# A change to a kernel

A Trainium2 kernel in raw Bass. Each change is traced through the code before it is run; then its result is given, and at the end why.

## The inputs

The reference program's inputs, by name, type and shape:

~~~text
x: float32 [6250, 256]
src: int32 [106250]
dst: int32 [106250]
L0_gnn_W1: float32 [256, 256]
L0_gnn_b1: float32 [256]
L0_gnn_W2: float32 [256, 256]
L0_gnn_b2: float32 [256]
L0_mix_W_qkv: float32 [256, 384]
L0_mix_W_out: float32 [128, 256]
L0_mix_b_out: float32 [256]
L0_ffn_W1: float32 [256, 1024]
L0_ffn_b1: float32 [1024]
L0_ffn_Wg: float32 [1024, 8]
L0_ffn_bg: float32 [8]
L0_ffn_Wd: float32 [8, 1024, 256]
L0_ffn_bd: float32 [8, 256]
L1_gnn_W_self: float32 [256, 256]
L1_gnn_W_neigh: float32 [256, 256]
L1_gnn_b: float32 [256]
L1_mix_w_qkv: float32 [256, 768]
L1_mix_b_qkv: float32 [768]
L1_mix_norm_g: float32 [256]
L1_mix_norm_b: float32 [256]
L1_mix_w_fc1: float32 [256, 768]
L1_mix_b_fc1: float32 [768]
L1_mix_w_fc2: float32 [768, 256]
L1_mix_b_fc2: float32 [256]
L1_ffn_sW1: float32 [256, 256]
L1_ffn_sb1: float32 [256]
L1_ffn_sW2: float32 [256, 128]
L1_ffn_sb2: float32 [128]
L1_ffn_sW3: float32 [128, 256]
L1_ffn_sb3: float32 [256]
L1_ffn_eW1: float32 [4, 256, 128]
L1_ffn_eb1: float32 [4, 128]
L1_ffn_eW2: float32 [4, 128, 64]
L1_ffn_eb2: float32 [4, 64]
L1_ffn_eW3: float32 [4, 64, 256]
L1_ffn_eb3: float32 [4, 256]
L1_ffn_gW: float32 [256, 4]
L1_ffn_gb: float32 [4]
~~~

## The kernel

This version passes the check below. Parts that the changes do not touch are left out, as marked.

~~~python
from contextlib import ExitStack
import concourse.bass as bass
from concourse import mybir
F32 = mybir.dt.float32
BF16 = mybir.dt.bfloat16
I32 = mybir.dt.int32
ALU = mybir.AluOpType
ACT = mybir.ActivationFunctionType
AX = mybir.AxisListType
P = 128
N = 6250
D = 256
E = 106250
T = -(-N // P)
LAST = N - (T - 1) * P
CH = -(-E // P)
CHR = 896
KC = CHR // P
PAD_DST = 8191
RING = 16
VIS = -(-(CH + T - 1) // RING) * RING
VI = VIS // RING
VC = CHR // P
# ... lines 24 to 29 stand in the diff
    def __init__(self, eng, sem, per=0):
        self.eng, self.sem, self.per, self.base, self.k = eng, sem, per, 0, 0
    def tile(self, t):
        assert self.k in (0, self.per)
        self.base, self.k = t * self.per, 0
        return self
    def __call__(self, ins):
        self.k += 1
        ins.then_inc(self.sem, 1)
        self.eng.wait_ge(self.sem, self.base + self.k)
class Step:
    def __init__(self, sem, depth=2):
        self.sem, self.depth = sem, depth
    def after(self, t):
# ... lines 44 to 60 stand in the diff
        def sb(name, shape, dt=F32):
            return ctx.enter_context(nc.sbuf_tensor(name, shape, dt))
        stage_sems = []
        def sem(name, keep=False):
            s = nc.alloc_semaphore(name=name)
            if not keep:
                stage_sems.append(s)
            return s
# ... lines 69 to 72 left out
        def dram(name, shape, dt=F32):
            return nc.dram_tensor(name, shape, dt, kind="Internal").ap()
        XN = sb("XN", [P, T * D])
        AR = sb("AR", [P, T * D + T * (D + 1)])
        ACC = AR[:, 0:T * D]
        KV = AR[:, T * D:T * (2 * D + 1)].rearrange("p (t c) -> p t c", c=D + 1)
        KVf = AR[:, T * D:T * (2 * D + 1)]
        R = AR[:, T * D:2 * T * D]
        WD = AR[:, 0:NE * HC * D]
        rows = sb("rows", [P, RING * D])
        wreg = sb("wreg", [P, 3600])
        work = sb("work", [P, 2048])
        mring = sb("mring", [P, 4 * P])
        idx_stage = sb("idx_stage", [P, RING], I32)
        src_idx = sb("src_idx", [P, CHR], I32)
        dst_rel = sb("dst_rel", [P, CHR])
        acc_at = sb("acc_at", [1, CHR], I32)
        ident = sb("ident", [P, P])
        iota = sb("iota", [P, P])
        bias_rows = sb("bias_rows", [P, 2 * D])
        stats = sb("stats", [P, 6])
        mv = sb("mv", [P, T, 6])
        rstd = sb("rstd", [P, T])
        nmr = sb("nmr", [P, T])
        dinv = sb("dinv", [P, T])
        invdeg = sb("invdeg", [P, T])
        deg = sb("deg", [P, T])
        newton = sb("newton", [P, 2 * T])
        gate = sb("gate", [P, T * NE])
        gtmp = sb("gtmp", [P, T * NE])
        gsml = sb("gsml", [P, 2 * T])
        ps = [ctx.enter_context(nc.psum_tensor(f"ps{b}", [P, 512], F32)) for b in range(8)]
# ... lines 105 to 111 stand in the diff
        s_m = sem("s_m", keep=True)
        s_st = sem("s_st", keep=True)
        s_go = sem("s_go", keep=True)
        s_g = [sem(f"s_g{u}", keep=True) for u in range(RING)]
        def bc(ap, parts=P):
            return ap.partition_broadcast(parts)
        def rsqrt(v, link, x, y, t, n):
            yi, ti = y.bitcast(I32), t.bitcast(I32)
            link(v.tensor_scalar(ti, x.bitcast(I32), 1, None, ALU.logical_shift_right))
            link(v.tensor_scalar(yi, ti, -1.0, MAGIC, ALU.mult, ALU.add))
            for _ in range(4):
                link(v.tensor_tensor(t, y, y, ALU.mult))
                link(v.tensor_tensor(t, t, x, ALU.mult))
                link(v.tensor_scalar(t, t, -0.5, 1.5, ALU.mult, ALU.add))
                link(v.tensor_tensor(y, y, t, ALU.mult))
        def row_stats(v, x, s_chain):
            with v.Fori(0, T) as i:
                v.bn_stats(mv[:, bass.ds(i, 1), :].rearrange("p t c -> p (t c)"), x[:, bass.ds(i * D, D)]).then_inc(s_chain, 1)
            v.wait_ge(s_chain, T)
        def norm_factors(v, link, var=newton[:, T:2 * T], tmp=newton[:, 0:T]):
# ... lines 132 to 146 left out
        ones = KVf[:, 7000:7000 + P]
# ... lines 148 to 151 left out
        with nc.Block() as block:
            s_x, s_e, s_sp, s_cst, s_iota = (sem(n) for n in ("x_in", "e_in", "e_pad", "consts", "iotas"))
            s_ef, s_et, s_oh, s_hm, s_dg = (sem(n) for n in ("ef", "et", "oh", "hm", "dg"))
            s_ds, s_tot, s_cv, s_vr, s_vf, s_vt = (sem(n) for n in ("ds", "tot", "cv", "vr", "vf", "vt"))
            s_at, s_ad, s_v0, s_lnf, s_xn, s_ve, s_sl = (sem(n) for n in ("at", "ad", "v0", "lnf", "xn0", "ve", "sl"))
# ... lines 157 to 181 left out
            def _(g):
# ... lines 183 to 190 left out
                g.affine_select(out=ident[:, :], in_=ident[:, :], compare_op=ALU.not_equal, fill=1.0, base=0,
                                pattern=[[-1, P]], channel_multiplier=1).then_inc(s_cst, 1)
# ... lines 193 to 197 left out
                for k in range(VC):
                    for a, pad in enumerate((src_pad, dst_pad)):
                        g.indirect_dma_start(out=e_i[:, a, k, :], out_offset=None, in_=pad,
                                             in_offset=bass.IndirectOffsetOnAxis(ap=newton[:, k:k + 1].bitcast(I32), axis=0)
                                             ).then_inc(s_vr, 16)
            @block.scalar
            def _(a):
                a.wait_ge(s_lnf, 1)
                with a.Fori(0, T) as i:
                    x = XN[:, bass.ds(i * D, D)]
                    a.activation(x, x, ACT.Identity, bias=nmr[:, bass.ds(i, 1)], scale=rstd[:, bass.ds(i, 1)]).then_inc(s_xn, 1)
# ... lines 209 to 233 left out
            def _(v):
# ... lines 235 to 268 left out
                tot, end, first, last, cnt, vend, dlt, junk = c
# ... lines 270 to 311 left out
        def col(t):
            return bass.ds(t * D, D)
        xrow = [work[:, b * D:(b + 1) * D] for b in range(2)]
        xT = [work[:, (2 + b) * D:(3 + b) * D] for b in range(2)]
        small = work[:, 1024:2048]
        bias_ps = ps[7]
        def load_bias(sp, dst, src, s):
            sp.dma_start(dst, src.partition_broadcast(P)).then_inc(s, 16)
        def start(eng, *steps):
            for step in steps:
                eng.sem_inc(step.sem, step.depth)
        def steps(prefix, names):
            return [Step(sem(prefix + n)) for n in names.split()]
# ... lines 325 to 335 left out
            def _(sp):
                sp.dma_start(w1kv[:, :, 0:D], A["L0_gnn_W1"].rearrange("(c p) n -> p c n", p=P)).then_inc(s_w, 16)
                sp.dma_start(w1kv[:, :, D:2 * D], A["L0_mix_W_qkv"][:, P:3 * P].rearrange("(c p) n -> p c n", p=P)).then_inc(s_w, 16)
                to_table(sp, 0, h, s_tab)
            @block.gpsimd
            def _(g):
                g.memset(KV[:, :, D:D + 1], 1.0).then_inc(s_one, 1)
# ... lines 343 to 396 left out
            def _(sp):
                sp.dma_start(wq, A["L0_mix_W_qkv"][:, 0:P].rearrange("(c p) n -> p c n", p=P)).then_inc(s_w, 16)
                sp.dma_start(wout, A["L0_mix_W_out"]).then_inc(s_w, 16)
                sp.dma_start(w2, A["L0_gnn_W2"].rearrange("(c p) n -> p c n", p=P)).then_inc(s_w, 16)
                sp.wait_ge(s_w, 48)
            @block.scalar
            def _(a):
                start(a, ex)
                def a_ex(t, b):
                    a.wait_ge(*sub.after(t))
                    a.wait_ge(*cx.room(t))
                    a.activation(erow[b], KV[:, bass.ds(t, 1), 0:P].rearrange("p t c -> p (t c)"), ACT.Exp).then_inc(ex.sem, 1)
                tiles(a, (a_ex, 0))
# ... lines 410 to 458 left out
        def aggregate(phase, tab, sync=None):
            with nc.Block() as block:
# ... lines 461 to 463 left out
                def _(a):
                    with a.Fori(0, VI) as i:
                        for q in range(RING // 4):
                            a.wait_ge(s_mm, (i + phase * VI) * RING + 4 * q + 4)
                            a.copy(idx_stage[:, 4 * q:4 * q + 4], src_idx[:, bass.ds(i * RING + 4 * q, 4)]).then_inc(s_st, 1)
                @block.gpsimd
                def _(g):
                    with g.Fori(0, VI) as i:
                        for q in range(RING // 4):
                            g.wait_ge(s_st, (i + phase * VI) * (RING // 4) + q + 1)
                            g.sem_inc(s_go, 1)
                            for u in range(4 * q, 4 * q + 4):
                                g.indirect_dma_start(out=rows[:, u * D:(u + 1) * D], out_offset=None, in_=tab,
                                                     in_offset=bass.IndirectOffsetOnAxis(ap=idx_stage[:, u:u + 1], axis=0)
                                                     ).then_inc(s_g[u], 16)
                @block.tensor
                def _(pe):
                    with pe.Fori(0, VI) as i:
                        turn = i + phase * VI
# ... lines 483 to 489 left out
                def _(v):
# ... lines 491 to 494 left out
                    def add(i, u):
                        at = v.value_load(acc_at[0:1, bass.ds(i * RING + u, 1)], min_val=0, max_val=(T - 1) * D)
# ... lines 497 to 518 left out
        s_z = sem("r_zero")
        with nc.Block() as block:
            @block.gpsimd
            def _(g):
                g.memset(R[:, (T - 1) * D:T * D], 0.0).then_inc(s_z, 1)
        aggregate(0, table[0], fetch_x)
        x1 = [small[:, b * D:(b + 1) * D] for b in range(2)]
        zt = [small[:, (2 + b) * D:(3 + b) * D] for b in range(2)]
        xT2 = [rows[:, b * 512:(b + 1) * 512] for b in range(2)]
        with nc.Block() as block:
            row, tp, xt, mm, z, w1, r, h, rb, wr = steps("b_", "row tp xt mm z x1 r h rb wr")
            s_tab, s_b = sem("b_tab"), sem("b_bias")
            @block.sync
            def _(sp):
                to_table(sp, 1, h, s_tab)
            @block.gpsimd
            def _(g):
                start(g, rb, wr)
                def g_rb(t, b):
                    g.tensor_tensor(R[:, col(t)], R[:, col(t)], b_row2, ALU.add).then_inc(rb.sem, 1)
                def g_wr(t, b):
                    g.wait_ge(*row.after(t))
                    g.wait_ge(*w1.after(t))
                    g.tensor_copy(XN[:, col(t)], x1[b]).then_inc(wr.sem, 1)
                tiles(g, (g_rb, 0), (g_wr, 1))
            @block.scalar
            def _(a):
                start(a, row, xt)
                def a_row(t, b):
# ... lines 548 to 555 left out
            def _(pe):
                start(pe, tp, mm)
                def p_tp(t, b):
# ... lines 559 to 565 left out
                def p_mm(t, b):
# ... lines 567 to 572 left out
                    pe.matmul(ps[2 + b][:, D:2 * D], xT2[b][:, 3 * P:4 * P], w2[:, 1, :], start=False, stop=True).then_inc(mm.sem, 1)
                tiles(pe, (p_tp, 0), (p_mm, 1))
            @block.vector
            def _(v):
# ... lines 577 to 579 left out
                def v_z(t, b):
                    v.wait_ge(*w1.room(t))
                    v.scalar_tensor_tensor(ps[4 + b][:, 0:D], ACC[:, col(t)], dinv[:, bass.ds(t, 1)], bias_ps[:, 0:D],
                                           ALU.mult, ALU.add).then_inc(z.sem, 1)
                def v_x1(t, b):
                    v.wait_ge(*z.after(t))
                    v.wait_ge(*tp.room(t))
                    v.wait_ge(*wr.room(t))
                    v.scalar_tensor_tensor(x1[b], ps[4 + b][:, 0:D], 0.0, XN[:, col(t)], ALU.max, ALU.add).then_inc(w1.sem, 1)
                def v_r(t, b):
                    v.wait_ge(*mm.after(t))
                    v.wait_ge(*rb.after(t))
                    v.tensor_tensor(R[:, col(t)], R[:, col(t)], ps[2 + b][:, 0:D], ALU.add).then_inc(r.sem, 1)
                def v_h(t, b):
                    v.wait_ge(*z.after(t))
                    v.tensor_scalar(ACC[:, col(t)], ps[2 + b][:, D:2 * D], dinv[:, bass.ds(t, 1)], None, ALU.mult).then_inc(h.sem, 1)
# ... lines 596 to 601 left out
        with nc.Block() as block:
# ... lines 603 to 605 left out
            def _(g):
                start(g, rx)
                def g_rx(t, b):
                    g.tensor_tensor(R[:, col(t)], R[:, col(t)], XN[:, col(t)], ALU.add).then_inc(rx.sem, 1)
                tiles(g, (g_rx, 0))
            @block.vector
            def _(v):
                start(v, z, xp)
                def v_z(t, b):
                    v.wait_ge(*xp.room(t))
                    v.scalar_tensor_tensor(ps[4 + b][:, 0:D], ACC[:, col(t)], dinv[:, bass.ds(t, 1)], b_row,
                                           ALU.mult, ALU.add).then_inc(z.sem, 1)
                def v_xp(t, b):
                    v.wait_ge(*z.after(t))
                    v.wait_ge(*rx.after(t))
                    v.scalar_tensor_tensor(XN[:, col(t)], ps[4 + b][:, 0:D], 0.0, R[:, col(t)], ALU.max, ALU.add).then_inc(xp.sem, 1)
                tiles(v, (v_z, 0), (v_xp, 1))
                v.wait_ge(*xp.after(T - 1))
# ... lines 624 to 682 stand in the diff
                    pe.transpose(ps[b][:, 0:P], xrow[b][:, 0:P], ident[:, :])
# ... lines 684 to 803 stand in the diff
                sp.dma_start(wns[:, :, 0:D], A["L1_gnn_W_neigh"].rearrange("(c p) n -> p c n", p=P)).then_inc(s_w, 16)
                sp.dma_start(wns[:, :, D:2 * D], A["L1_gnn_W_self"].rearrange("(c p) n -> p c n", p=P)).then_inc(s_w, 16)
                load_bias(sp, b_row, A["L1_gnn_b"], s_w)
                load_bias(sp, b_row2, A["L1_mix_b_fc2"], s_w)
                to_table(sp, 2, tb, s_tab)
# ... lines 809 to 814 stand in the diff
                g.tensor_tensor(b_row, b_row, b_row2, ALU.add).then_inc(s_bs, 1)
                g.wait_ge(s_bs, 1)
                def g_rb(t, b):
                    g.wait_ge(*r.after(t))
                    g.tensor_tensor(R[:, col(t)], R[:, col(t)], b_row, ALU.add).then_inc(rb.sem, 1)
                def g_wr(t, b):
                    g.tensor_copy(XN[:, col(t)], x3[b][:, 0:D]).then_inc(wr.sem, 1)
# ... lines 822 to 828 stand in the diff
                    a.wait_ge(*wr.room(t))
                    a.activation(x3[b][:, 0:D], XN[:, col(t)], ACT.Identity, bias=nmr[:, bass.ds(t, 1)],
                                 scale=rstd[:, bass.ds(t, 1)]).then_inc(row.sem, 1)
                tiles(a, (a_row, 0))
            @block.tensor
            def _(pe):
                start(pe, tp, mm)
                pe.wait_ge(s_w, 4 * 16)
                pe.wait_ge(s_one, 2)
                def p_tp(t, b):
                    pe.wait_ge(*row.after(t))
                    pe.wait_ge(*xt.room(t))
                    pe.transpose(ps[b][:, 0:P], x3[b][:, 0:P], ident[:, :])
                    pe.transpose(ps[b][:, P:D], x3[b][:, P:D], ident[:, :]).then_inc(tp.sem, 1)
                def p_mm(t, b):
                    first, last = (isinstance(t, int) and t == q for q in (0, T - 1))
                    n = LAST if last else P
                    for c in range(2):
                        pe.matmul(ps[5 + c][:, 0:D + 1], x3[b][0:n, c * P:(c + 1) * P], x3[b][0:n, :], start=first, stop=last,
                                  skip_group_check=True)
                    pe.wait_ge(*xt.after(t))
                    pe.wait_ge(*tb.room(t))
                    pe.wait_ge(*r.room(t))
                    pe.matmul(ps[2 + b][:, :], xT3[b][:, 0:P], wns[:, 0, :], start=True, stop=False)
                    pe.matmul(ps[2 + b][:, :], xT3[b][:, P:D], wns[:, 1, :], start=False, stop=True).then_inc(mm.sem, 1)
# ... lines 854 to 860 stand in the diff
                def v_xt(t, b):
                    v.wait_ge(*tp.after(t))
                    v.wait_ge(*mm.room(t))
                    v.tensor_copy(xT3[b], ps[b][:, 0:D]).then_inc(xt.sem, 1)
                def v_r(t, b):
                    v.wait_ge(*mm.after(t))
                    v.tensor_tensor(R[:, col(t)], XN[:, col(t)], ps[2 + b][:, D:2 * D], ALU.add).then_inc(r.sem, 1)
                def v_tb(t, b):
                    v.tensor_copy(ACC[:, col(t)], ps[2 + b][:, 0:D]).then_inc(tb.sem, 1)
                tiles(v, (v_xt, 0), (v_r, 0), (v_tb, 0))
        wqkv = rows[:, 0:1536].rearrange("p (c n) -> p c n", c=2)
        gram = rows[:, 1536:2048].rearrange("p (c n) -> p c n", c=2)
        t1 = rows[:, 2048:2560].rearrange("p (c n) -> p c n", c=2)
        wq1T = rows[:, 2560:3072].rearrange("p (c n) -> p c n", c=2)
        abd = rows[:, 3072:3328].rearrange("p (c n) -> p c n", c=2)
        abT = rows[:, 3328:3584].rearrange("p (c n) -> p c n", c=2)
        bqc = rows[:, 3584:3586]
# ... lines 878 to 890 left out
        with nc.Block() as block:
            s_w, s_v, s_p, s_a, s_z3 = (sem("i_" + n) for n in "w v p a z".split())
            @block.sync
            def _(sp):
                sp.dma_start(wqkv, A["L1_mix_w_qkv"].rearrange("(c p) n -> p c n", p=P)).then_inc(s_w, 16)
                sp.dma_start(bqkv, A["L1_mix_b_qkv"].rearrange("(a n) -> a n", a=1)).then_inc(s_w, 16)
                sp.dma_start(bqc, A["L1_mix_b_qkv"][0:D].rearrange("(c p) -> p c", p=P), allow_slow_non_contiguous=True).then_inc(s_w, 16)
                sp.dma_start(fc1, A["L1_mix_w_fc1"].rearrange("(c p) n -> p c n", p=P)).then_inc(s_w, 16)
                sp.dma_start(fc2, A["L1_mix_w_fc2"].rearrange("(k p) n -> p k n", p=P)).then_inc(s_w, 16)
                sp.dma_start(lng, A["L1_mix_norm_g"].rearrange("(c p) -> p c", p=P), allow_slow_non_contiguous=True).then_inc(s_w, 16)
                sp.dma_start(lnb, A["L1_mix_norm_b"].rearrange("(c p) -> p c", p=P), allow_slow_non_contiguous=True).then_inc(s_w, 16)
                sp.dma_start(fb1, A["L1_mix_b_fc1"].rearrange("(k p) -> p k", p=P), allow_slow_non_contiguous=True).then_inc(s_w, 16)
                sp.wait_ge(s_w, 8 * 16)
            @block.gpsimd
            def _(g):
                g.memset(ACC, 0.0).then_inc(s_z3, 1)
                g.memset(rows[:, 3072:3328], 0.0).then_inc(s_z3, 1)
                g.memset(nval, float(N)).then_inc(s_z3, 1)
            @block.scalar
            def _(a):
                a.wait_ge(s_v, 13)
                for c in range(2):
                    a.activation(att[:, c, :], att[:, c, :], ACT.Exp, bias=nmx[:, c:c + 1], scale=64.0 ** -0.5).then_inc(s_a, 1)
            @block.tensor
            def _(pe):
# ... lines 916 to 933 left out
                for m in range(2):
                    for c in range(2):
                        ins = pe.transpose(ps[4][:, m * D + c * P:m * D + (c + 1) * P], wqkv[:, c, m * P:(m + 1) * P], ident[:, :])
# ... lines 937 to 987 left out
        ht = [work[:, 1536 + b * D:1536 + (b + 1) * D] for b in range(2)]
# ... lines 989 to 991 left out
        with nc.Block() as block:
            row, xc, tp, xt, gm, y, ln, t2, hx, f1, gl, f2, o, ry = steps("j_", "row xc tp xt gm y ln t2 hx f1 gl f2 o ry")
            s_c = sem("j_chain")
# ... lines 995 to 1005 left out
            def _(a):
                start(a, row, hx, gl)
                def a_row(t, b):
                    a.wait_ge(*tp.room(t))
                    a.copy(xrow[b], XN[:, col(t)]).then_inc(row.sem, 1)
                def a_hx(t, b):
                    a.wait_ge(*t2.after(t))
                    a.wait_ge(*f1.room(t))
                    for c in range(2):
                        ins = a.activation(hT1[b][:, c * P:(c + 1) * P], ps[1][:, c * P:(c + 1) * P], ACT.Identity,
                                           bias=lnb[:, c:c + 1], scale=lng[:, c:c + 1])
                    ins.then_inc(hx.sem, 1)
                def a_gl(t, b):
                    a.wait_ge(*f1.after(t))
                    a.wait_ge(*f2.room(t))
                    for k in range(6):
                        ins = a.activation(uT[b][:, k * P:(k + 1) * P], ps[4 + 2 * b + k // 4][:, k % 4 * P:(k % 4 + 1) * P], ACT.Gelu,
                                           bias=fb1[:, k:k + 1])
# ... lines 1024 to 1026 left out
            def _(pe):
                start(pe, tp, gm, t2, f1, f2)
                def p_tp(t, b):
# ... lines 1030 to 1033 left out
                def p_gm(t, b):
                    pe.wait_ge(*xt.after(t))
                    pe.wait_ge(*y.after(t - 1))
                    for c in range(2):
                        ins = pe.matmul(ps[2][:, 0:D], xT[b][:, c * P:(c + 1) * P], g1[:, c, :], start=c == 0, stop=c == 1)
# ... lines 1039 to 1067 left out
                def v_y(t, b):
                    v.wait_ge(*gm.after(t))
                    v.wait_ge(*xc.after(t))
                    v.wait_ge(*ry.room(t))
                    v.tensor_tensor(yt[b], XN[:, col(t)], ps[2][:, 0:D], ALU.add).then_inc(y.sem, 1)
# ... lines 1073 to 1095 left out
            def _(sp):
                sp.dma_start(gw, A["L1_ffn_gW"].rearrange("(c p) n -> p c n", p=P)).then_inc(s_w9, 16)
                load_bias(sp, gbr, A["L1_ffn_gb"], s_w9)
                sp.wait_ge(s_w9, 32)
            @block.vector
            def _(v):
                with v.Fori(0, T) as i:
                    v.scalar_tensor_tensor(R[:, col(i)], ACC[:, col(i)], invdeg[:, bass.ds(i, 1)], R[:, col(i)], ALU.mult,
                                           ALU.add).then_inc(s_r, 1)
                v.wait_ge(s_r, T)
                row_stats(v, R, s_sl)
                norm_factors(v, Chain(v, s_n))
        NG = 4
# ... lines 1109 to 1112 left out
            def _(g):
                start(g, wr)
                def g_wr(t, b):
                    g.wait_ge(*xt.after(t))
                    g.tensor_copy(XN[:, col(t)], xT[b]).then_inc(wr.sem, 1)
                tiles(g, (g_wr, 0))
            @block.scalar
            def _(a):
                start(a, row)
                def a_row(t, b):
                    a.wait_ge(*tp.room(t))
                    a.activation(xrow[b], R[:, col(t)], ACT.Identity, bias=nmr[:, bass.ds(t, 1)],
                                 scale=rstd[:, bass.ds(t, 1)]).then_inc(row.sem, 1)
                tiles(a, (a_row, 0))
# ... lines 1127 to 1166 left out
            def _(g):
                g.memset(wreg[:, 2048:2560], 0.0).then_inc(s_z5, 1)
# ... lines 1169 to 1189 left out
            def _(a):
                a.wait_ge(s_v, 2)
                a.activation(lgt, lgt, ACT.Exp).then_inc(s_a, 1)
                a.wait_ge(s_v, 42)
                a.activation(rank, rank, ACT.Exp).then_inc(s_a, 1)
# ... lines 1195 to 1228 left out
        wst = [small[:, 8 * b:8 * b + NG + 1] for b in range(2)]
        wT = [small[0:NG + 1, 64 + b * P:64 + (b + 1) * P] for b in range(2)]
# ... lines 1231 to 1236 left out
            def _(sp):
                with sp.Fori(0, T - 1) as i:
                    sp.wait_ge(*ad.after(i))
                    sp.dma_start(out[bass.ds(i * P, P), :], R[:, bass.ds(i * D, D)]).then_inc(s_o, 16)
                sp.wait_ge(*ad.after(T - 1))
                sp.dma_start(out[(T - 1) * P:N, :], R[0:LAST, (T - 1) * D:T * D]).then_inc(s_o, 16)
                sp.wait_ge(s_o, T * 16)
# ... lines 1244 to 1339 left out
~~~

## The check

Each version is built for the chip and then run in the instruction-level simulator with its race detector on. The run must end, and the outputs must be finite and agree with the reference within bounds. A version can fail by a data race, a semaphore race, a deadlock, NaN or inf, wrong values, a read of memory that it has not written, or a refusal by the build. The simulator fills memory that was never written with NaN and refuses most reads of bytes that still belong to an earlier tile. The race detector takes semaphore waits and drains, with what follows from them, as order. Queue order serves between TensorE's matmuls and transposes, except in the row-tile case below; on another engine it does not order a compute instruction's write after an earlier compute instruction's read, whatever the distance. It also counts as data races, when nothing orders them, two engines on one PSUM bank and 32-partition quadrant, reads included; two matmuls from different row tiles of one tiling mode into one bank and quadrant; and two Pool instructions in which different Q7 cores both read or both write the same 16 partitions, the cores being counted from each operand's start partition. A wait on an engine's compute instruction covers its earlier compute instructions. Most reads of SBUF or PSUM bytes last written under another tensor's name are refused, padding included.

## Change 1, to the kernel above

~~~diff
--- before.py
+++ after.py
@@ -24,6 +24,10 @@
 HID = 1024
 NE = 8
 HC = HID // P
+REG = (T + 1) * P
+JUNK = NE * REG
+ZERO = JUNK + P
+BLK = (N + NE * (P - 1)) // P
 EPS = 1e-5
 MAGIC = 1597463007.0
 class Chain:
@@ -44,17 +48,18 @@
         return self.sem, t + 1 + self.depth
     def room(self, t):
         return self.sem, t + 1
-def tiles(eng, *parts):
+def tiles(eng, *parts, n=T):
     def turn(t, parity):
         for part, lag in parts:
-            if not isinstance(t, int) or 0 <= t - lag < T:
+            if not isinstance(t, int) or 0 <= t - lag < n:
                 part(t - lag, (parity + lag) % 2)
-    for t in range(3):
+    head = 3 + (n - 5) % 2
+    for t in range(head):
         turn(t, t % 2)
-    with eng.Fori(0, (T - 5) // 2) as i:
-        turn(2 * i + 3, 1)
-        turn(2 * i + 4, 0)
-    for t in range(T - 2, T + max(lag for _, lag in parts)):
+    with eng.Fori(0, (n - 2 - head) // 2) as i:
+        turn(2 * i + head, head % 2)
+        turn(2 * i + head + 1, (head + 1) % 2)
+    for t in range(n - 2, n + max(lag for _, lag in parts)):
         turn(t, t % 2)
 def build(nc, A, out):
     with ExitStack() as ctx:
@@ -105,7 +110,12 @@
         table = [dram(f"table{n}", [T * P, D]) for n in range(3)]
         src_pad, dst_pad = dram("src_pad", [CHR, P], I32), dram("dst_pad", [CHR, P], I32)
         at_dram = dram("at_dram", [CHR], I32)
-        h_spill = dram("h_spill", [T, P, HID])
+        h_sorted = dram("h_sorted", [ZERO + P, HID])
+        y_sorted = dram("y_sorted", [BLK * P, D])
+        pos_f = sb("pos_f", [P, T])
+        pos_all = sb("pos_all", [P, T], I32)
+        prob = sb("prob", [P, T])
+        pos_stage = sb("pos_stage", [P, 2], I32)
         s_pool0 = sem("s_pool0", keep=True)
         s_mm = sem("s_mm", keep=True)
         s_ac = sem("s_ac", keep=True)
@@ -624,59 +634,79 @@
                 row_stats(v, XN, s_sl)
                 norm_factors(v, Chain(v, s_n))
         ff1 = wreg[:, 0:2048].rearrange("p (c n) -> p c n", c=2)
-        wg = wreg[:, 2048:2048 + HC * NE].rearrange("p (k n) -> p k n", n=NE)
-        hb = wreg[:, 2112:2112 + HC]
-        bgr = wreg[:, 2120:2120 + NE]
-        i8 = wreg[:, 2128:2128 + NE]
-        bd = wreg[0:NE, 2304:2304 + D]
-        hT = [rows[:, b * HID:(b + 1) * HID] for b in range(2)]
-        hL = [rows[:, (2 + b) * HID:(3 + b) * HID] for b in range(2)]
+        b1row = wreg[:, 2048:2048 + HID]
+        wg = wreg[:, 3072:3072 + HC * NE].rearrange("p (k n) -> p k n", n=NE)
+        bgr, i8 = wreg[:, 3136:3144], wreg[:, 3144:3152]
+        ltri = wreg[:, 3152:3152 + P]
+        ones = wreg[:, 3280:3280 + P]
+        valid, junk_row = wreg[:, 3408:3408 + T], wreg[:, 3457:3457 + T]
+        cnt = wreg[:, 3506:3514]
+        pcol = wreg[:, 3514:3515]
+        hr = [rows[:, b * HID:(b + 1) * HID] for b in range(2)]
+        hT = [rows[:, (2 + b) * HID:(3 + b) * HID] for b in range(2)]
+        l8, key, rnk = ([small[:, 64 * q + 8 * b:64 * q + 8 * b + 8] for b in range(2)] for q in range(3))
+        m1x, km, pos = ([small[:, 256 + 2 * q + b:257 + 2 * q + b] for b in range(2)] for q in range(3))
         s_wd = sem("s_wd")
+        bdtab = AR[:, NE * HC * D:NE * HC * D + NE * D]
         gate3 = gate[:, :].rearrange("p (t e) -> p t e", e=NE)
         gtmp3 = gtmp[:, :].rearrange("p (t e) -> p t e", e=NE)
         with nc.Block() as block:
-            row, tp, xt, mm, gl, lg, lc = steps("f_", "row tp xt mm gl lg lc")
-            s_w, s_sp, s_v, s_a = sem("f_w"), [sem("f_sp0"), sem("f_sp1")], sem("f_v"), sem("f_a")
+            row, tp, xt, mm, hb, gl, t8, ht, lg, sl, pf, ps_ = steps("f_", "row tp xt mm hb gl t8 ht lg sl pf pos")
+            s_w, s_sc, s_c1, s_c2, s_k, s_kc = sem("f_w"), [sem("f_sc0"), sem("f_sc1")], sem("f_c1"), sem("f_c2"), sem("f_k"), sem("f_kc")
             @block.sync
             def _(sp):
                 sp.dma_start(ff1, A["L0_ffn_W1"].rearrange("(c p) n -> p c n", p=P)).then_inc(s_w, 16)
                 sp.dma_start(wg, A["L0_ffn_Wg"].rearrange("(k p) n -> p k n", p=P)).then_inc(s_w, 16)
-                sp.dma_start(hb, A["L0_ffn_b1"].rearrange("(k p) -> p k", p=P), allow_slow_non_contiguous=True).then_inc(s_w, 16)
+                load_bias(sp, b1row, A["L0_ffn_b1"], s_w)
                 load_bias(sp, bgr, A["L0_ffn_bg"], s_w)
-                sp.dma_start(bd, A["L0_ffn_bd"]).then_inc(s_w, 16)
-                sp.wait_ge(s_w, 5 * 16)
+                sp.wait_ge(s_w, 4 * 16)
                 for e in range(NE):
                     sp.dma_start(WD[:, e * HC * D:(e + 1) * HC * D].rearrange("p (k n) -> p k n", n=D),
                                  A["L0_ffn_Wd"][e].rearrange("(k p) n -> p k n", p=P)).then_inc(s_wd, 16)
-                for b in range(2):
-                    sp.sem_inc(s_sp[b], 16)
-                def s_h(t, b):
-                    sp.wait_ge(*gl.after(t))
-                    sp.dma_start(h_spill[bass.ds(t, 1)].rearrange("t p n -> (t p) n"), hT[b]).then_inc(s_sp[b], 16)
-                tiles(sp, (s_h, 0))
-                sp.wait_ge(s_sp[0], 16 * 26)
-                sp.wait_ge(s_sp[1], 16 * 25)
+                load_bias(sp, bdtab, A["L0_ffn_bd"].rearrange("e n -> (e n)"), s_wd)
+            @block.gpsimd
+            def _(g):
+                g.memset(ltri, 1.0).then_inc(s_k, 1)
+                g.memset(ones, 1.0).then_inc(s_k, 1)
+                g.memset(valid, 1.0).then_inc(s_k, 1)
+                g.memset(junk_row, 0.0).then_inc(s_k, 1)
+                g.iota(idx_stage[:, 0:1], pattern=[[0, 1]], base=0, channel_multiplier=1).then_inc(s_k, 1)
+                g.iota(idx_stage[:, 8:16], pattern=[[REG, NE]], base=0, channel_multiplier=0).then_inc(s_k, 1)
+                g.wait_ge(s_k, 6)
+                g.affine_select(out=ltri, in_=ltri, compare_op=ALU.is_gt, fill=0.0, base=0, pattern=[[1, P]],
+                                channel_multiplier=-1).then_inc(s_k, 1)
+                g.affine_select(out=valid[:, T - 1:T], in_=valid[:, T - 1:T], compare_op=ALU.is_gt, fill=0.0, base=LAST,
+                                pattern=[[0, 1]], channel_multiplier=-1).then_inc(s_k, 1)
+                def g_sc(t, b):
+                    g.wait_ge(*ps_.after(t))
+                    g.wait_ge(*gl.after(t))
+                    g.sem_inc(s_go, 1)
+                    g.indirect_dma_start(out=h_sorted, out_offset=bass.IndirectOffsetOnAxis(ap=pos_stage[:, b:b + 1], axis=0),
+                                         in_=hr[b], in_offset=None).then_inc(s_sc[b], 16)
+                tiles(g, (g_sc, 0))
+                g.wait_ge(s_sc[0], 16 * 25)
+                g.wait_ge(s_sc[1], 16 * 24)
             @block.scalar
             def _(a):
-                start(a, row, gl)
-                a.wait_ge(s_w, 5 * 16)
+                start(a, row, gl, ht)
                 def a_row(t, b):
                     a.wait_ge(*tp.room(t))
                     a.activation(xrow[b], XN[:, col(t)], ACT.Identity, bias=nmr[:, bass.ds(t, 1)],
                                  scale=rstd[:, bass.ds(t, 1)]).then_inc(row.sem, 1)
                 def a_gl(t, b):
-                    a.wait_ge(*mm.after(t))
+                    a.wait_ge(*hb.after(t))
+                    a.activation(hr[b], hr[b], ACT.Gelu).then_inc(gl.sem, 1)
+                def a_ht(t, b):
+                    a.wait_ge(*t8.after(t))
                     a.wait_ge(*lg.room(t))
-                    a.wait_ge(s_sp[b], 8 * (t - b) + 16)
-                    for k in range(HC):
-                        ins = a.activation(hT[b][:, k * P:(k + 1) * P], ps[2 + 2 * b + k // 4][:, k % 4 * P:(k % 4 + 1) * P],
-                                           ACT.Gelu, bias=hb[:, k:k + 1])
-                    ins.then_inc(gl.sem, 1)
-                tiles(a, (a_row, 0), (a_gl, 1))
+                    a.copy(hT[b][:, 0:512], ps[6][:, :])
+                    a.copy(hT[b][:, 512:1024], ps[7][:, :]).then_inc(ht.sem, 1)
+                tiles(a, (a_row, 0), (a_gl, 1), (a_ht, 2))
             @block.tensor
             def _(pe):
-                start(pe, tp, mm, lg)
-                pe.wait_ge(s_w, 5 * 16)
+                start(pe, tp, mm, t8, lg, pf)
+                pe.wait_ge(s_w, 4 * 16)
+                pe.wait_ge(s_k, 8)
                 def p_tp(t, b):
                     pe.wait_ge(*row.after(t))
                     pe.wait_ge(*xt.room(t))
@@ -684,120 +714,224 @@
                     pe.transpose(ps[b][:, P:D], xrow[b][:, P:D], ident[:, :]).then_inc(tp.sem, 1)
                 def p_mm(t, b):
                     pe.wait_ge(*xt.after(t))
-                    pe.wait_ge(*gl.room(t))
+                    pe.wait_ge(*hb.after(t - 1))
+                    for c in range(2):
+                        for h in range(2):
+                            ins = pe.matmul(ps[2 + h][:, :], xT[b][:, c * P:(c + 1) * P], ff1[:, c, h * 512:(h + 1) * 512],
+                                            start=c == 0, stop=c == 1)
+                    ins.then_inc(mm.sem, 1)
+                def p_t8(t, b):
+                    pe.wait_ge(*gl.after(t))
+                    pe.wait_ge(*ht.after(t - 1))
                     for k in range(HC):
-                        o = ps[2 + 2 * b + k // 4][:, k % 4 * P:(k % 4 + 1) * P]
-                        for c in range(2):
-                            ins = pe.matmul(o, ff1[:, c, k * P:(k + 1) * P], xT[b][:, c * P:(c + 1) * P], start=c == 0, stop=c == 1)
-                    ins.then_inc(mm.sem, 1)
+                        ins = pe.transpose(ps[6 + k // 4][:, k % 4 * P:(k % 4 + 1) * P], hr[b][:, k * P:(k + 1) * P], ident[:, :])
+                    ins.then_inc(t8.sem, 1)
                 def p_lg(t, b):
-                    pe.wait_ge(*gl.after(t))
-                    pe.wait_ge(*lc.room(t))
+                    pe.wait_ge(*ht.after(t))
+                    pe.wait_ge(*sl.after(t - 1))
                     for k in range(HC):
-                        ins = pe.matmul(ps[6 + b][:, 0:NE], hT[b][:, k * P:(k + 1) * P], wg[:, k, :], start=k == 0, stop=k == HC - 1)
+                        ins = pe.matmul(ps[4][:, 0:NE], hT[b][:, k * P:(k + 1) * P], wg[:, k, :], start=k == 0, stop=k == HC - 1)
                     ins.then_inc(lg.sem, 1)
-                tiles(pe, (p_tp, 0), (p_mm, 0), (p_lg, 1))
+                def p_pf(t, b):
+                    pe.wait_ge(*sl.after(t))
+                    pe.wait_ge(*ps_.after(t - 1))
+                    pe.matmul(ps[5][:, 0:NE], ltri, gtmp[:, bass.ds(t * NE, NE)], start=True, stop=True)
+                    pe.matmul(ps[5][:, NE:2 * NE], ones, gtmp[:, bass.ds(t * NE, NE)], start=True, stop=True).then_inc(pf.sem, 1)
+                tiles(pe, (p_tp, 0), (p_pf, 3), (p_mm, 1), (p_t8, 2), (p_lg, 2))
             @block.vector
             def _(v):
-                start(v, xt, lc)
-                v.wait_ge(s_w, 5 * 16)
+                start(v, xt, hb, sl, ps_)
+                link = Chain(v, s_kc)
+                v.wait_ge(s_w, 4 * 16)
+                v.wait_ge(s_k, 8)
+                link(v.tensor_copy(pcol, idx_stage[:, 0:1]))
+                link(v.tensor_copy(cnt, idx_stage[:, 8:16]))
+                link(v.tensor_scalar(i8, iota[:, 0:NE], -1.0, float(NE), ALU.mult, ALU.add))
+                link(v.tensor_scalar(junk_row, valid, -1.0, 1.0, ALU.mult, ALU.add))
+                link(v.tensor_scalar(pos[0], pcol, float(JUNK), None, ALU.add))
+                link(v.tensor_scalar(junk_row, junk_row, pos[0], None, ALU.mult))
+                c1, c2 = Chain(v, s_c1, 5), Chain(v, s_c2, 4)
                 def v_xt(t, b):
                     v.wait_ge(*tp.after(t))
                     v.wait_ge(*mm.room(t))
                     v.tensor_copy(xT[b], ps[b][:, 0:D]).then_inc(xt.sem, 1)
-                def v_lc(t, b):
+                def v_hb(t, b):
+                    v.wait_ge(*mm.after(t))
+                    v.wait_ge(*t8.room(t))
+                    if not isinstance(t, int) or t >= 2:
+                        v.wait_ge(s_sc[b], 8 * (t - b))
+                    v.tensor_tensor(hr[b][:, 0:512], ps[2][:, :], b1row[:, 0:512], ALU.add)
+                    v.tensor_tensor(hr[b][:, 512:1024], ps[3][:, :], b1row[:, 512:1024], ALU.add).then_inc(hb.sem, 1)
+                def v_sl(t, b):
+                    c1.tile(t)
                     v.wait_ge(*lg.after(t))
-                    v.tensor_tensor(gate[:, bass.ds(t * NE, NE)], ps[6 + b][:, 0:NE], bgr, ALU.add).then_inc(lc.sem, 1)
-                tiles(v, (v_xt, 0), (v_lc, 1))
+                    v.wait_ge(*pf.room(t))
+                    c1(v.tensor_tensor(l8[b], ps[4][:, 0:NE], bgr, ALU.add))
+                    c1(v.tensor_copy(gate[:, bass.ds(t * NE, NE)], l8[b]))
+                    c1(v.tensor_reduce(m1x[b], l8[b], AX.X, ALU.max))
+                    c1(v.scalar_tensor_tensor(key[b], l8[b], m1x[b], i8, ALU.is_equal, ALU.mult))
+                    c1(v.tensor_reduce(km[b], key[b], AX.X, ALU.max))
+                    v.tensor_scalar(gtmp[:, bass.ds(t * NE, NE)], key[b], km[b], valid[:, bass.ds(t, 1)], ALU.is_equal, ALU.mult).then_inc(sl.sem, 1)
+                def v_pos(t, b):
+                    c2.tile(t)
+                    v.wait_ge(*pf.after(t))
+                    if not isinstance(t, int) or t >= 2:
+                        v.wait_ge(s_sc[b], 8 * (t - b))
+                    c2(v.tensor_tensor(rnk[b], ps[5][:, 0:NE], cnt, ALU.add))
+                    c2(v.scalar_tensor_tensor(key[b], rnk[b], 1.0, gtmp[:, bass.ds(t * NE, NE)], ALU.mult, ALU.mult, accum_out=pos[b]))
+                    c2(v.tensor_tensor(cnt, cnt, ps[5][:, NE:2 * NE], ALU.add))
+                    c2(v.tensor_scalar(pos_stage[:, b:b + 1], pos[b], junk_row[:, bass.ds(t, 1)], None, ALU.add))
+                    v.tensor_copy(pos_f[:, bass.ds(t, 1)], pos_stage[:, b:b + 1]).then_inc(ps_.sem, 1)
+                tiles(v, (v_xt, 0), (v_pos, 3), (v_hb, 1), (v_sl, 2))
         def wide(x, n):
             return x.unsqueeze(2).broadcast_to([P, T, n])
-        with nc.Block() as block:
-            s_v, s_a = sem("g_v"), sem("g_a")
+        zrow = rows[:, 0:HID]
+        tail_i = idx_stage[:, 0:NE]
+        ecol = small[:, 600:664]
+        bt = [ecol[:, 8 * q:8 * q + 8] for q in range(4)]
+        bcol = [ecol[:, 32 + q:33 + q] for q in range(8)]
+        btab = [rows[0:1, 3 * HID + q * P:3 * HID + q * P + P].bitcast(I32) for q in range(3)]
+        with nc.Block() as block:
+            s_v, s_a, s_ti, s_z, s_zt, s_bt, s_bp = (sem("g_" + n) for n in "v a ti z zt bt bp".split())
             mxg, sm = gsml[:, 0:T], gsml[:, T:2 * T]
+            @block.sync
+            def _(sp):
+                sp.wait_ge(s_z, 1)
+                sp.dma_start(h_sorted[ZERO:ZERO + P, :], zrow).then_inc(s_zt, 16)
+                sp.wait_ge(s_zt, 16)
+            @block.gpsimd
+            def _(g):
+                g.memset(zrow, 0.0).then_inc(s_z, 1)
+                g.wait_ge(s_z, 1)
+                g.wait_ge(s_ti, 1)
+                for e in range(NE):
+                    g.indirect_dma_start(out=h_sorted, out_offset=bass.IndirectOffsetOnAxis(ap=tail_i[:, e:e + 1], axis=0),
+                                         in_=zrow, in_offset=None).then_inc(s_bt, 16)
+                g.wait_ge(s_bt, NE * 16)
             @block.scalar
             def _(a):
-                a.wait_ge(s_v, 3)
+                a.wait_ge(s_a, 1)
                 a.activation(gate[:, :], gate[:, :], ACT.Exp).then_inc(s_a, 1)
+            @block.tensor
+            def _(pe):
+                pe.wait_ge(s_bp, 1)
+                for q in range(3):
+                    pe.transpose(ps[0][0:1, q * P:(q + 1) * P], bcol[4 + q], ident[:, :]).then_inc(s_bp, 1)
             @block.vector
             def _(v):
                 link = Chain(v, s_v)
-                link(v.tensor_scalar(i8, iota[:, 0:NE], -1.0, float(NE), ALU.mult, ALU.add))
+                link(v.tensor_scalar(tail_i, cnt, pcol, None, ALU.add))
+                v.sem_inc(s_ti, 1)
                 link(v.tensor_reduce(mxg, gate3, AX.X, ALU.max))
                 link(v.tensor_tensor(gate3, gate3, wide(mxg, NE), ALU.subtract))
-                v.wait_ge(s_a, 1)
+                v.sem_inc(s_a, 1)
+                nb, end, st, jk = bt
+                nbi = nb.bitcast(I32)
+                link(v.tensor_scalar(nb, iota[:, 0:NE], -float(REG), float(P - 1), ALU.mult, ALU.add))
+                link(v.tensor_tensor(nb, nb, cnt, ALU.add))
+                link(v.tensor_copy(nbi, nb))
+                link(v.tensor_scalar(nbi, nbi, 7, None, ALU.arith_shift_right))
+                link(v.tensor_copy(jk, nbi))
+                link(v.tensor_copy(nb, jk))
+                link(v.tensor_tensor_scan(end, ones[:, 0:NE], nb, 0.0, ALU.mult, ALU.add))
+                link(v.tensor_tensor(st, end, nb, ALU.subtract))
+                eb, sb_, rw, ok, hoff, eoff, doff, _ = bcol
+                link(v.tensor_scalar(jk, end, pcol, 0.0, ALU.is_le, ALU.add, accum_out=eb))
+                link(v.scalar_tensor_tensor(jk, iota[:, 0:NE], eb, st, ALU.is_equal, ALU.mult, accum_out=sb_))
+                link(v.tensor_tensor(rw, pcol, sb_, ALU.subtract))
+                link(v.tensor_scalar(rw, rw, float(P), None, ALU.mult))
+                link(v.scalar_tensor_tensor(rw, eb, float(REG), rw, ALU.mult, ALU.add))
+                link(v.tensor_scalar(ok, eb, float(NE), None, ALU.is_lt))
+                link(v.tensor_scalar(rw, rw, ok, None, ALU.mult))
+                link(v.tensor_scalar(ok, ok, -1.0, 1.0, ALU.mult, ALU.add))
+                link(v.scalar_tensor_tensor(hoff, ok, float(ZERO), rw, ALU.mult, ALU.add))
+                link(v.scalar_tensor_tensor(jk, iota[:, 0:NE], -float(REG / P), st, ALU.mult, ALU.add))
+                link(v.tensor_scalar(jk, jk, float(P), None, ALU.mult))
+                link(v.tensor_tensor(gtmp3, gtmp3, jk.unsqueeze(1).broadcast_to([P, T, NE]), ALU.mult))
+                link(v.tensor_reduce(mxg, gtmp3, AX.X, ALU.add))
+                link(v.tensor_tensor(mxg, mxg, pos_f[:, :], ALU.add))
+                link(v.tensor_tensor(pos_all[:, :], mxg, valid, ALU.mult))
+                link(v.tensor_scalar(eb, eb, NE - 1.0, None, ALU.min))
+                link(v.tensor_scalar(eoff, eb, float(HC * D), None, ALU.mult))
+                link(v.tensor_scalar(doff, eb, float(D), None, ALU.mult))
+                v.sem_inc(s_bp, 1)
+                v.wait_ge(s_bp, 4)
+                for q in range(3):
+                    link(v.tensor_copy(btab[q], ps[0][0:1, q * P:(q + 1) * P]))
+                v.wait_ge(s_a, 2)
                 link(v.tensor_reduce(sm, gate3, AX.X, ALU.add))
-                link(v.reciprocal(sm, sm))
-                link(v.tensor_tensor(gate3, gate3, wide(sm, NE), ALU.mult))
-                link(v.tensor_reduce(mxg, gate3, AX.X, ALU.max))
-                link(v.tensor_tensor(gtmp3, gate3, wide(mxg, NE), ALU.is_equal))
-                link(v.tensor_tensor(gtmp3, gtmp3, i8.unsqueeze(1).broadcast_to([P, T, NE]), ALU.mult))
-                link(v.tensor_reduce(mxg, gtmp3, AX.X, ALU.max))
-                link(v.tensor_tensor(gtmp3, gtmp3, wide(mxg, NE), ALU.is_equal))
-                link(v.tensor_tensor(gate3, gate3, gtmp3, ALU.mult))
-        wst = [small[:, b * NE:(b + 1) * NE] for b in range(2)]
-        wT = [small[0:NE, 64 + b * P:64 + (b + 1) * P] for b in range(2)]
-        with nc.Block() as block:
-            wc, wt, wtc, bm, ax = steps("e_", "wc wt wtc bm ax")
+                link(v.reciprocal(prob[:, :], sm))
+        hoff, eoff, doff = btab
+        hL = [rows[:, b * HID:(b + 1) * HID] for b in range(2)]
+        bT = [(rows[:, 2 * HID:3 * HID], work[:, 0:HID])[b] for b in range(2)]
+        yb = [small[:, b * D:(b + 1) * D] for b in range(2)]
+        with nc.Block() as block:
+            t8, c1, c2, ex, y = steps("e_", "t8 c1 c2 ex y")
             s_hl = [sem("e_h0"), sem("e_h1")]
-            dn, ad = Step(sem("e_down"), 4), Step(sem("e_added"), 4)
-            s_c = sem("e_chain")
+            s_ys = [sem("e_y0"), sem("e_y1")]
             @block.sync
             def _(sp):
                 def s_h(t, b):
-                    sp.wait_ge(*bm.room(t))
-                    sp.dma_start(hL[b], h_spill[bass.ds(t, 1)].rearrange("t p n -> (t p) n")).then_inc(s_hl[b], 16)
-                tiles(sp, (s_h, 0))
+                    at = sp.value_load(hoff[0:1, bass.ds(t, 1)], min_val=0, max_val=ZERO)
+                    sp.wait_ge(*t8.room(t))
+                    sp.dma_start(hL[b], h_sorted[bass.ds(at, P), :]).then_inc(s_hl[b], 16)
+                def s_y(t, b):
+                    sp.wait_ge(*y.after(t))
+                    sp.dma_start(y_sorted[bass.ds(t * P, P), :], yb[b]).then_inc(s_ys[b], 16)
+                tiles(sp, (s_h, 0), (s_y, 2), n=BLK)
+                for b in range(2):
+                    sp.wait_ge(s_ys[b], 16 * (BLK // 2))
+            @block.scalar
+            def _(a):
+                start(a, c2)
+                def a_c(t, b):
+                    a.wait_ge(*t8.after(t))
+                    a.wait_ge(*ex.room(t))
+                    a.copy(bT[b][:, 512:1024], ps[2 * b + 1][:, :]).then_inc(c2.sem, 1)
+                tiles(a, (a_c, 0), n=BLK)
             @block.tensor
             def _(pe):
-                start(pe, wt, bm, dn)
-                pe.wait_ge(s_wd, NE * 16)
-                def p_w(t, b):
-                    pe.wait_ge(*wc.after(t))
-                    pe.wait_ge(*wtc.room(t))
-                    pe.transpose(ps[4 + b][0:NE, 0:P], wst[b], ident[:, :]).then_inc(wt.sem, 1)
-                def p_e(t, b):
+                start(pe, t8, ex)
+                pe.wait_ge(s_wd, (NE + 1) * 16)
+                def p_t8(t, b):
                     pe.wait_ge(s_hl[b], 8 * (t - b) + 16)
-                    for q in range(NE // 2):
-                        pe.wait_ge(*ad.room(4 * t + q))
-                        for e in (2 * q, 2 * q + 1):
-                            for k in range(HC):
-                                ins = pe.matmul(ps[q][:, e % 2 * D:(e % 2 + 1) * D], hL[b][:, k * P:(k + 1) * P],
-                                                WD[:, (e * HC + k) * D:(e * HC + k + 1) * D], start=k == 0, stop=k == HC - 1)
-                        ins.then_inc(dn.sem, 1)
-                    pe.wait_ge(*wtc.after(t))
-                    pe.wait_ge(*ax.room(t))
-                    pe.matmul(ps[6 + b][:, 0:D], wT[b], bd, start=True, stop=True).then_inc(bm.sem, 1)
-                tiles(pe, (p_w, 0), (p_e, 0))
+                    pe.wait_ge(*c1.room(t))
+                    pe.wait_ge(*c2.room(t))
+                    for k in range(HC):
+                        ins = pe.transpose(ps[2 * b + k // 4][:, k % 4 * P:(k % 4 + 1) * P], hL[b][:, k * P:(k + 1) * P], ident[:, :])
+                    ins.then_inc(t8.sem, 1)
+                def p_ex(t, b):
+                    at = pe.value_load(eoff[0:1, bass.ds(t, 1)], min_val=0, max_val=(NE - 1) * HC * D)
+                    pe.wait_ge(*c1.after(t))
+                    pe.wait_ge(*c2.after(t))
+                    pe.wait_ge(*y.room(t))
+                    for k in range(HC):
+                        ins = pe.matmul(ps[4 + b][:, 0:D], bT[b][:, k * P:(k + 1) * P], WD[:, bass.ds(at + k * D, D)],
+                                        start=k == 0, stop=k == HC - 1)
+                    ins.then_inc(ex.sem, 1)
+                tiles(pe, (p_t8, 0), (p_ex, 1), n=BLK)
             @block.vector
             def _(v):
-                start(v, wc, wtc, ad, ax)
-                chain = Chain(v, s_c, NE + 1)
-                def v_wc(t, b):
-                    v.wait_ge(*wt.room(t))
-                    v.tensor_copy(wst[b], gate[:, bass.ds(t * NE, NE)]).then_inc(wc.sem, 1)
-                def v_wtc(t, b):
-                    v.wait_ge(*wt.after(t))
-                    v.wait_ge(*bm.room(t))
-                    v.tensor_copy(wT[b], ps[4 + b][0:NE, 0:P]).then_inc(wtc.sem, 1)
-                def v_add(t, b):
-                    chain.tile(t)
-                    x = XN[:, col(t)]
-                    for q in range(NE // 2):
-                        v.wait_ge(*dn.after(4 * t + q))
-                        for e in (2 * q, 2 * q + 1):
-                            chain(v.scalar_tensor_tensor(x, ps[q][:, e % 2 * D:(e % 2 + 1) * D], gate[:, bass.ds(t * NE + e, 1)], x,
-                                                         ALU.mult, ALU.add))
-                        v.sem_inc(ad.sem, 1)
-                    v.wait_ge(*bm.after(t))
-                    chain(v.tensor_tensor(x, x, ps[6 + b][:, 0:D], ALU.add))
-                    v.sem_inc(ax.sem, 1)
-                tiles(v, (v_wc, 0), (v_wtc, 0), (v_add, 0))
+                start(v, c1, y)
+                def v_c(t, b):
+                    v.wait_ge(*t8.after(t))
+                    v.wait_ge(*ex.room(t))
+                    v.tensor_copy(bT[b][:, 0:512], ps[2 * b][:, :]).then_inc(c1.sem, 1)
+                def v_y(t, b):
+                    at = v.value_load(doff[0:1, bass.ds(t, 1)], min_val=0, max_val=(NE - 1) * D)
+                    v.wait_ge(*ex.after(t))
+                    if not isinstance(t, int) or t >= 2:
+                        v.wait_ge(s_ys[b], 8 * (t - b))
+                    v.tensor_tensor(yb[b], ps[4 + b][:, 0:D], bdtab[:, bass.ds(at, D)], ALU.add).then_inc(y.sem, 1)
+                tiles(v, (v_c, 0), (v_y, 1), n=BLK)
         retire_sems()
         wns = wreg[:, 0:1024].rearrange("p (c n) -> p c n", c=2)
+        yg = [rows[:, b * D:(b + 1) * D] for b in range(2)]
         x3 = [work[:, b * (D + 1):(b + 1) * (D + 1)] for b in range(2)]
         xT3 = [small[:, b * D:(b + 1) * D] for b in range(2)]
         with nc.Block() as block:
-            row, tp, xt, mm, tb, r, rb, wr = steps("h_", "row tp xt mm tb r rb wr")
+            row, tp, xt, mm, tb, r, rb, wr, pc, ya = steps("h_", "row tp xt mm tb r rb wr pc ya")
+            s_yg = [sem("h_yg0"), sem("h_yg1")]
             s_w, s_sl, s_n, s_nf, s_one, s_tab, s_bs = (sem("h_" + n) for n in "w sl n nf one tab bs".split())
             @block.sync
             def _(sp):
@@ -809,6 +943,12 @@
             @block.gpsimd
             def _(g):
                 start(g, rb, wr)
+                def g_y(t, b):
+                    g.wait_ge(*pc.after(t))
+                    g.sem_inc(s_go, 1)
+                    g.indirect_dma_start(out=yg[b], out_offset=None, in_=y_sorted,
+                                         in_offset=bass.IndirectOffsetOnAxis(ap=pos_stage[:, b:b + 1], axis=0)).then_inc(s_yg[b], 16)
+                tiles(g, (g_y, 0))
                 for b in range(2):
                     g.memset(x3[b][:, D:D + 1], 1.0).then_inc(s_one, 1)
                 g.wait_ge(s_w, 4 * 16)
@@ -822,7 +962,11 @@
                 tiles(g, (g_rb, 0), (g_wr, 0))
             @block.scalar
             def _(a):
-                start(a, row)
+                start(a, row, pc)
+                def a_pc(t, b):
+                    a.wait_ge(*ya.room(t))
+                    a.copy(pos_stage[:, b:b + 1], pos_all[:, bass.ds(t, 1)]).then_inc(pc.sem, 1)
+                tiles(a, (a_pc, 0))
                 a.wait_ge(s_nf, 1)
                 def a_row(t, b):
                     a.wait_ge(*mm.room(t))
@@ -854,7 +998,12 @@
                 tiles(pe, (p_tp, 0), (p_mm, 0))
             @block.vector
             def _(v):
-                start(v, xt, r, tb)
+                start(v, xt, r, tb, ya)
+                def v_ya(t, b):
+                    v.wait_ge(s_yg[b], 8 * (t - b) + 16)
+                    v.scalar_tensor_tensor(XN[:, col(t)], yg[b], prob[:, bass.ds(t, 1)], XN[:, col(t)], ALU.mult, ALU.add).then_inc(ya.sem, 1)
+                tiles(v, (v_ya, 0))
+                v.wait_ge(*ya.after(T - 1))
                 row_stats(v, XN, s_sl)
                 norm_factors(v, Chain(v, s_n))
                 v.sem_inc(s_nf, 1)
~~~

### Trace

1. Hunks in order.
- Constants: T=49, LAST=106, REG=6400, JUNK=51200, ZERO=51328, BLK=7266//128=56.
- `tiles` takes `n`.
- `h_sorted` and `y_sorted` replace `h_spill`. New SBUF: `pos_f`, `pos_all`, `prob`, `pos_stage`.
- Block f: `wreg` is recut, `bdtab` lies in AR, ranking uses ps[4] and ps[5], transposes use ps[6] and ps[7], and Pool scatters with `s_sc`.
- Block g: tail zeros, per-block offsets `btab`, ps[0].
- Block e: one expert per 128-row block, ps[0..5], register-held offsets.
- Block h: a gather through `pos_stage`, then an add into XN.

2. Does `tiles` cover every turn? For n=49, head=3, 22 passes give turns 3..46, then 47 onward. For n=56, head=3+51%2=4, 25 passes give 4..53, then 54 onward. Parity at head 4 is 0. A lag-3 part starts at turn 3 inside the loop with t=2i and b=(1+3)%2=0. At t-lag=0 the symbolic wait `8 * (t - b)` is 0. Coverage is complete.

3. Space. XN 50176 and AR 100548 make 150724. rows 16384, wreg 14400, work 8192 and mring 2048 bring 191748. idx_stage 64 and three of 3584 bring 202564. ident, iota and bias_rows add 3072: 205636. stats 24, mv 1176, five of 196, newton 392, gate and gtmp 3136, gsml 392 bring 211736. The new 596 makes 212332. The Trainium skill's SBUF page gives about 208 KiB usable, 212992. Rounding each tensor to 32 bytes gives about 212672. It fits at that rounding; the raw allocator's exact rounding and lines 69 to 72 are not printed, so a small doubt remains.

4. Overlays. wreg ends at `pcol`, column 3514 of 3600. `bdtab` is AR 16384..18431, beyond WD and below 25137. It overlies R, but WD already overlay R's start, and R is next written in block h by `v_r`. In rows, `hr` takes 0..2047 and `hT` 2048..4095. The pieces of `small` are disjoint.

5. Block f, order of waits. At turn t PE runs tp(t), pf(t-3), mm(t-1), t8(t-2), lg(t-2). VectorE runs xt(t), pos(t-3), hb(t-1), sl(t-2). ACT runs row(t), gl(t-1), ht(t-2). Is there a cycle? pf(t-3) needs sl(t-3) and pos(t-4), both from VectorE's turn t-1. hb(t-1) needs mm(t-1), which precedes t8 on PE, and scatter t-3, which needs pos(t-3), just before it, and gl(t-3). t8(t-2) needs gl(t-2) from ACT's turn t-1. sl(t-2) needs lg(t-2), which needs ht(t-2). Every edge points back. The first trip's `after(-1)` equals 2, which `start` supplies.

6. PSUM in f. ps[2] and ps[3] are rewritten by mm(t) only after `hb.after(t - 1)`; ps[6] and ps[7] only after `ht.after(t - 1)`; ps[4] after `sl.after(t - 1)`; ps[5] after `ps_.after(t - 1)`. Two start=True matmuls share ps[5]. The PSUM page warns that the second clears the first group's bits. Both groups are single matmuls on disjoint columns, so nothing accumulates afterwards and the data stands.

7. Can `key[b]` race, being used by `v_sl` and `v_pos`? pos(t) follows pf(t), which waited for sl(t); the call writing it in pos is chained. pos(t) also learns through pf(t) that the `pos_f` copy of t-1, and hence t-2, finished. The chains contain exactly 5 and 4 calls, so `assert self.k in (0, self.per)` holds.

8. `hr[b]` and `pos_stage`. Tile 2 waits s_sc[0] >= 16, scatter 0 complete; tile 47 waits s_sc[1] >= 8*46=368, or 23 scatters. Scatter t cannot be issued before hb(t) and pos(t), so later increments cannot satisfy these waits. The final waits, 25*16 and 24*16, match 49 tiles.

9. Scatter addresses. `ltri` is 1 for column > partition, so ps[5] holds the count of earlier rows in the tile; `cnt` starts at e*6400 from the iota. Rows 106..127 of tile 48 add 51306..51327, inside JUNK. Each expert has at most 6250 rows, so regions do not meet. Several scatters are in flight on `h_sorted`, but the real rows are disjoint. Whether the detector uses resolved rows or the whole declared range is not settled here.

10. Block g. Tail rows e*6400+n_e+0..127 end by 6377 within the region; the sync DMA writes 51328..51455. They are disjoint. The vector's first increment of `s_a` releases ACT, and ACT's makes 2; `s_bp` goes 1 then 4. Neither wait can be met by another increment. `gate` is not touched by VectorE between `s_a` 1 and 2.

11. Offsets. The scan of ceil(n_e/128) gives `end`; `eb` counts ends not above p. Then hoff=eb*6400+(p-st)*128, or ZERO when eb=8. `eb` is clipped to 7 before eoff and doff. Token positions become st*128+rank; invalid rows become 0. `prob` is 1/sum exp(l-max), the winning probability. At most 56 blocks can be needed, which equals BLK. The accumulator's reduction operator is taken as a sum; it is not printed otherwise.

12. Is unwritten DRAM read? Rows past n_e in a partial block come from the tail zeros, unused blocks read ZERO, and all 56 blocks of `y_sorted` are stored. The upper end 51328+128 equals the size of `h_sorted`.

13. Block e. `btab` lies at rows 3072..3455, above bT[0] (2048..3071), so it survives. s_h(t) waits t8(t-2). t8(t) waits c1(t-2) and c2(t-2). The copies wait ex(t-2). ex waits y(t-2). y(t) waits store t-2; that store sits at sync turn t, after s_h(t), needing only t8(t-2). VectorE reads ps[2b] and ACT ps[2b+1], separate banks. The final 16*28 fits 56 blocks. No cycle appears.

14. Block h. a_pc(t) waits ya(t-2), which waited for gather t-2, so `pos_stage` and `yg[b]` are free. The last tile's wait is 8*48+16=400, 25 gathers. Statistics begin after `ya.after(T - 1)`. ACT's copy of integers below 7168 is exact in fp32.

15. `g.sem_inc(s_go, 1)` now adds counts to a kept semaphore. No printed line waits on it; lines 483 to 518 are left out, so nothing is concluded.

16. No fault was found. The riskiest new access is the reuse of `hr[b]` by VectorE while the scatter reads it, closed by `v.wait_ge(s_sc[b], 8 * (t - b))`. Remaining doubts are the detector's view of scatters and the narrow SBUF margin. The forecast is a pass.

Verdict before the run: it passes the check (chance of passing: 70 in 100).

### Result

The version passed the check.

## Why change 1 passed

A near version produced NaN or inf:

~~~text
NonfiniteError: y_sorted has 5632 nan elements, 17.1875% of the runs that the gather moves
~~~

From that version to this one (the hunks that bear on the fault; 7 others are left out):

~~~diff
--- before.py
+++ after.py
@@ -112,6 +111,7 @@
         src_pad, dst_pad = dram("src_pad", [CHR, P], I32), dram("dst_pad", [CHR, P], I32)
         at_dram = dram("at_dram", [CHR], I32)
-        h_sorted = dram("h_sorted", [SPARE, HID])
-        y_sorted = dram("y_sorted", [SPARE + BLK * P, D])
+        h_sorted = dram("h_sorted", [ZERO + P, HID])
+        y_sorted = dram("y_sorted", [BLK * P, D])
+        pos_f = sb("pos_f", [P, T])
         pos_all = sb("pos_all", [P, T], I32)
         prob = sb("prob", [P, T])
@@ -778,8 +779,8 @@
                         v.wait_ge(s_sc[b], 8 * (t - b))
                     c2(v.tensor_tensor(rnk[b], ps[5][:, 0:NE], cnt, ALU.add))
-                    c2(v.scalar_tensor_tensor(key[b], rnk[b], 1.0, sel[b], ALU.mult, ALU.mult, accum_out=pos[b]))
+                    c2(v.scalar_tensor_tensor(key[b], rnk[b], 1.0, gtmp[:, bass.ds(t * NE, NE)], ALU.mult, ALU.mult, accum_out=pos[b]))
                     c2(v.tensor_tensor(cnt, cnt, ps[5][:, NE:2 * NE], ALU.add))
                     c2(v.tensor_scalar(pos_stage[:, b:b + 1], pos[b], junk_row[:, bass.ds(t, 1)], None, ALU.add))
-                    v.tensor_copy(pos_all[:, bass.ds(t, 1)], pos_stage[:, b:b + 1]).then_inc(ps_.sem, 1)
+                    v.tensor_copy(pos_f[:, bass.ds(t, 1)], pos_stage[:, b:b + 1]).then_inc(ps_.sem, 1)
                 tiles(v, (v_xt, 0), (v_pos, 3), (v_hb, 1), (v_sl, 2))
         def wide(x, n):
@@ -845,17 +846,21 @@
                 link(v.tensor_scalar(ok, ok, -1.0, 1.0, ALU.mult, ALU.add))
                 link(v.scalar_tensor_tensor(hoff, ok, float(ZERO), rw, ALU.mult, ALU.add))
-                link(v.tensor_scalar(yoff, pcol, float(P), float(SPARE), ALU.mult, ALU.add))
-                link(v.scalar_tensor_tensor(yoff, yoff, ok, rw, ALU.mult, ALU.add))
+                link(v.scalar_tensor_tensor(jk, iota[:, 0:NE], -float(REG / P), st, ALU.mult, ALU.add))
+                link(v.tensor_scalar(jk, jk, float(P), None, ALU.mult))
+                link(v.tensor_tensor(gtmp3, gtmp3, jk.unsqueeze(1).broadcast_to([P, T, NE]), ALU.mult))
+                link(v.tensor_reduce(mxg, gtmp3, AX.X, ALU.add))
+                link(v.tensor_tensor(mxg, mxg, pos_f[:, :], ALU.add))
+                link(v.tensor_tensor(pos_all[:, :], mxg, valid, ALU.mult))
                 link(v.tensor_scalar(eb, eb, NE - 1.0, None, ALU.min))
                 link(v.tensor_scalar(eoff, eb, float(HC * D), None, ALU.mult))
                 link(v.tensor_scalar(doff, eb, float(D), None, ALU.mult))
                 v.sem_inc(s_bp, 1)
-                v.wait_ge(s_bp, 5)
-                for q in range(4):
+                v.wait_ge(s_bp, 4)
+                for q in range(3):
                     link(v.tensor_copy(btab[q], ps[0][0:1, q * P:(q + 1) * P]))
                 v.wait_ge(s_a, 2)
                 link(v.tensor_reduce(sm, gate3, AX.X, ALU.add))
                 link(v.reciprocal(prob[:, :], sm))
-        hoff, yoff, eoff, doff = btab
+        hoff, eoff, doff = btab
         hL = [rows[:, b * HID:(b + 1) * HID] for b in range(2)]
         bT = [(rows[:, 2 * HID:3 * HID], work[:, 0:HID])[b] for b in range(2)]
@@ -872,7 +877,6 @@
                     sp.dma_start(hL[b], h_sorted[bass.ds(at, P), :]).then_inc(s_hl[b], 16)
                 def s_y(t, b):
-                    at = sp.value_load(yoff[0:1, bass.ds(t, 1)], min_val=0, max_val=SPARE + (BLK - 1) * P)
                     sp.wait_ge(*y.after(t))
-                    sp.dma_start(y_sorted[bass.ds(at, P), :], yb[b]).then_inc(s_ys[b], 16)
+                    sp.dma_start(y_sorted[bass.ds(t * P, P), :], yb[b]).then_inc(s_ys[b], 16)
                 tiles(sp, (s_h, 0), (s_y, 2), n=BLK)
                 for b in range(2):
~~~

The easiest place to break is the gather's index for the 22 padding rows of tile 48 (rows 106..127, since `LAST` is 106). While sorting, those rows carry JUNK + p, 51306..51327, so the scatter drops them outside every expert's region.

`link(v.tensor_tensor(pos_all[:, :], mxg, valid, ALU.mult))` turns them into 0. Their `gtmp` is zero, so `mxg` holds only JUNK + p, and `valid` clears it. Row 0 of `y_sorted` is written: `sp.dma_start(y_sorted[bass.ds(t * P, P), :], yb[b])` stores all 56 blocks, rows 0..7167. Valid tokens get st*128 + rank, inside the blocks in use.

The near version copied `pos_stage` straight into `pos_all`, so the JUNK rows went to the gather. Its `y_sorted` stores went to expert regions or from `SPARE` up (its value is not printed; the `h_sorted` size that replaced it, ZERO + P, suggests 51456), so rows 51306..51327 were never written. The message fits exactly: 22 rows of 256 are 5632 elements, and 5632 of 128 x 256 = 32768 is 17.1875%. The deciding rule comes from the check and the message: the simulator fills memory that was never written with NaN, and a gather that moves such float rows of a DRAM tensor meets it.

On a chip. No chip run of this version is shown, and a pass in the simulator leaves that open.

The trace in hindsight. The forecast was right. Step 11 decides it with "invalid rows become 0", together with step 12's "all 56 blocks of `y_sorted` are stored"; the two close the risk that the near version's NaN shows, though step 16 ranked `hr[b]` as riskier. The result settles step 3's open margin (212332 raw, 212672 rounded, under about 208 KiB) as far as the build goes, and step 9's doubt about scatters in flight on `h_sorted`. Step 11 guessed that the accumulator sums. Step 15 rested on lines left out, and drew nothing from them.

To carry over. When a change routes rows through a sorted table and gathers them back by stored positions, trace the padding rows' indices of the last partial tile into the gather, and check that each lands on a row that some store has written.
